# A change to a kernel

A Trainium2 kernel in raw Bass. Each change is traced through the code before it is run; then its result is given, and at the end why.

## The inputs

From the reference program:

~~~python
kernel_name = 'mk_metaformer_d2_conv_nchw512_r4_e2f136'
~~~

The reference program's inputs, by name, type and shape:

~~~text
x: float32 [8, 128, 32, 32]
L0_conv_gn_w: float32 [128]
L0_conv_gn_b: float32 [128]
L0_conv_qkv_w: float32 [384, 128]
L0_conv_qkv_b: float32 [384]
L0_conv_proj_w: float32 [128, 128]
L0_conv_proj_b: float32 [128]
L0_ffn_router_w: float32 [128, 8]
L0_ffn_router_b: float32 [8]
L0_ffn_w1: float32 [8, 128, 256]
L0_ffn_b1: float32 [8, 256]
L0_ffn_wg: float32 [8, 256, 256]
L0_ffn_bg: float32 [8, 256]
L0_ffn_wv: float32 [8, 256, 256]
L0_ffn_bv: float32 [8, 256]
L0_ffn_w2: float32 [8, 256, 128]
L0_ffn_b2: float32 [8, 128]
L1_conv_w_qkv: float32 [384, 128, 1, 1]
L1_conv_w_dw: float32 [384, 1, 5, 5]
L1_conv_w_pw: float32 [384, 8, 1, 1]
L1_conv_w_proj: float32 [128, 256, 1, 1]
L1_conv_bn_gamma: float32 [128]
L1_conv_bn_beta: float32 [128]
L1_conv_bn_mean: float32 [128]
L1_conv_bn_var: float32 [128]
L1_ffn_gate_w: float32 [128, 8]
L1_ffn_w1: float32 [8, 128, 512]
L1_ffn_b1: float32 [8, 512]
L1_ffn_w2: float32 [8, 512, 128]
L1_ffn_b2: float32 [8, 128]
L1_ffn_ln_g: float32 [128]
L1_ffn_ln_b: float32 [128]
~~~

## The kernel

This version passes the check below. Parts that the changes do not touch are left out, as marked.

~~~python
from contextlib import ExitStack
import numpy as np
import concourse.bass as bass
from concourse import mybir
F32 = mybir.dt.float32
BF16 = mybir.dt.bfloat16
ALU = mybir.AluOpType
ACT = mybir.ActivationFunctionType
AX = mybir.AxisListType
C = 128
B = 8
T = 1024
# ... lines 13 to 533 left out
        ones, before = sb("ones", [C, C], BF16), sb("before", [C, C], BF16)
        self.ones, self.before = ones[:], before[:]
# ... lines 536 to 1164 left out
class Banks:
    def __init__(self, sem, banks, order):
        self.filled = [sem(f"bank{n}_filled") for n in banks]
        self.freed = [sem(f"bank{n}_freed") for n in banks]
        self.banks, self.number = banks, {unit: n for n, unit in enumerate(order)}
# ... lines 1170 to 1185 left out
def project_qkv(nc, sb, sem, bank, w, X, planes, bands, vkm0, ksm0, toeplitz, q_dram):
# ... lines 1187 to 1193 left out
    order = []
    for b in range(B + 1):
        if b < B:
            order += [("qkv", b, s, n) for s in range(3) for n in range(2)]
        if b:
            order.append(("vk", b - 1))
        if b < B:
            order += [("kv", b, u) for u in range(4)]
    banks = Banks(sem, (4, 5, 6, 7), order)
# ... lines 1203 to 1349 left out
            normalize(0)
            for b in range(B):
                if b + 1 < B:
                    copy_centred(b + 1)
                turn(b)
                if b:
                    mask(b - 1)
                if b + 1 < B:
                    normalize(b + 1)
            mask(B - 1)
            dve.wait_ge(masked, 2 * B)
def convolve(nc, sb, sem, bank, w, planes, bands, toeplitz):
    out = sb("out", [C, 32, B * SIDE], F32)
    set_done, set_copied, turned = sem("set_done"), sem("set_copied"), sem("turned")
    bands_loaded = [sem(f"bands{r}_loaded") for r in range(SETS)]
    PART = 32 * TAPS * SIDE // SETS
    with nc.Block() as block:
        @block.sync
        def _(sp):
            for s in range(1, 3):
                for r in range(SETS):
                    sp.wait_ge(set_done, (s - 1) * SETS + r + 1)
                    sp.dma_start(bands[:].rearrange("c n x -> c (n x)")[:, r * PART:(r + 1) * PART],
                                 toeplitz[s, :, r * PART:(r + 1) * PART]).then_inc(bands_loaded[r], 16)
            for r in range(SETS):
                sp.wait_ge(bands_loaded[r], 32)
        @block.tensor
        def _(pe):
            for s in range(3):
                for r in range(SETS):
                    done = s * SETS + r
                    if done >= 2:
                        pe.wait_ge(set_copied, done - 1)
                    if s:
                        pe.wait_ge(bands_loaded[r], 16 * s)
                    for dy in DY_ORDER:
                        y0, y1 = max(0, PAD - dy), min(SIDE, SIDE + PAD - dy)
                        for j in range(4):
                            for k in range(4):
                                rows, m = slice(32 * k, 32 * k + 32), 4 * r + j
                                plane = planes[rows, s, m, :].rearrange("x (b y) -> x b y", y=SIDE)
                                sums = bank[32 * j:32 * j + 32, done % 2 * 4 + k, 0:B * SIDE].rearrange("x (b y) -> x b y", y=SIDE)
                                ins = pe.matmul(sums[:, :, y0:y1], bands[rows, m * TAPS + dy, :],
                                                plane[:, :, y0 + dy - PAD:y1 + dy - PAD],
                                                start=(dy == DY_ORDER[0]), stop=(dy == DY_ORDER[-1]))
                    ins.then_inc(set_done, 1)
        @block.scalar
        def _(act):
            for s in range(3):
                for r in range(SETS):
                    done = s * SETS + r
                    act.wait_ge(set_done, done + 1)
                    if s and r == 0:
                        act.wait_ge(turned, B * s)
                    act.activation(out[:, 4 * r:4 * r + 4, :], bank[:, done % 2 * 4:done % 2 * 4 + 4, 0:B * SIDE],
                                   ACT.Copy).then_inc(set_copied, 1)
        @block.vector
        def _(dve):
            for s in range(3):
                dve.wait_ge(set_copied, SETS * (s + 1))
                for b in range(B):
                    dve.transpose(planes[:, s].rearrange("c m n -> c (m n)")[:, b * T:(b + 1) * T]
                                  .rearrange("c (y x) -> c y x", x=SIDE),
                                  out[:, :, b * SIDE:(b + 1) * SIDE].rearrange("x i y -> x y i")).then_inc(turned, 1)
            dve.wait_ge(turned, B * 3)
def attend_and_route(nc, sb, sem, bank, w, X, planes, vkm0, ksm0, q_dram, xd_dram, table, resident, records):
    q0 = sb("q0", [C, 2, T], F32)
    qa = sb("qa", [C, T], F32)
    kT = sb("kT", [C, TC, C], F32)
    vT = sb("vT", [C, TC, C + 1], F32)
    vk = sb("vk", [C, C + 1], F32)
    vkm = sb("vkm", [C, C], F32)
    ksm = sb("ksm", [C, C], F32)
    rd = sb("rd", [C, 4, HALF], F32)
    o = sb("o", [C, 4, HALF], F32)
    yb = sb("yb", [C, 2, HALF], F32)
    inv = sb("inv", [C, 1], F32)
    shift = sb("shift", [C, 1], F32)
    bn_log = sb("bn_log", [C, 1], F32)
    order = [("router", 0)]
# ... lines 1430 to 1442 stand in the diff
            order += [("proj", b - 1, n) for n in range(2)]
    banks = Banks(sem, tuple(range(6)), order)
    turned = Banks(sem, (6, 7), [("turn", b, n) for b in range(B) for n in range(2)])
    def dead(s, first, end):
        return planes[:, s].rearrange("c m n -> c (m n)")[:, first:end]
    rows = [dead(s, 0, 2 * G * ROW).rearrange("t (q k r) -> t q k r", q=G, k=2) for s in (2, 1)]
    blank = dead(2, 3 * T, 3 * T + BLANKS * SQ * ROW).rearrange("t (n r) -> t n r", n=BLANKS)
    wres, bres = resident
    router = sb("router", [C, E], F32)
    scaled_router = sb("scaled_router", [C, E], F32)
    ln_bias = sb("ln_bias", [C, C], F32)
    router_bias = sb("router_bias", [C, G, E], F32)
    stats = sb("stats", [C, G, 6], F32)
    mv = sb("mv", [C, G, 2], F32)
    rs = sb("rs", [C, G], F32)
    rs2 = sb("rs2", [C, G], F32)
    shift1 = sb("shift1", [C, G], F32)
    shift2 = sb("shift2", [C, G], F32)
    scale1 = sb("scale1", [C, G], F32)
    small = {n: sb(n, [C, G, E], F32) for n in
             ("logits", "shifted", "e", "key", "without", "eq2", "key2", "slot", "at")}
    hot = [[sb(f"best{p}", [C, G, E], F32), sb(f"second{p}", [C, G, E], F32)] for p in range(2)]
    per = {n: sb(n, [C, G], F32) for n in ("lmax", "esum", "k1", "l2", "e2", "k2")}
    gates = sb("gates", [C, 2, G, 2], F32)
    place = sb("place", [C, G, 2], F32)
    places = sb("places", [C, 2, G, 2], mybir.dt.uint32)
    mask = sb("mask", [C, 2, G + 1, E], BF16)
    base = sb("base", [C, E], F32)
    count = sb("count", [C, E], F32)
    past = sb("past", [C, E, TOKENS // SLOT], F32)
    tiles = sb("tiles", [C, E], F32)
    ends = sb("ends", [C, E], F32)
    pad = sb("pad", [C, E], F32)
    passed = sb("passed", [C, TILES, E], F32)
    skip = sb("skip", [C, TILES, E], F32)
    ex = sb("ex", [C, TILES], F32)
    un = sb("un", [C, TILES], F32)
    base_i = sb("base_i", [C, E], mybir.dt.int32)
    router_step, router_ready, routing_set = sem("router_step"), sem("router_ready"), sem("routing_set")
    stats_part, stats_ready, stats_logged, rstd_ready = sem("stats_part"), sem("stats_ready"), sem("stats_logged"), sem("rstd_ready")
    affine_step, affine_ready, rows_ready, turn_read = sem("affine_step"), sem("affine_ready"), sem("rows_ready"), sem("turn_read")
    chosen, exp_ready, mask_ready, located, placed = sem("chosen"), sem("exp_ready"), sem("mask_ready"), sem("located"), sem("placed")
    second_exp, gates_ready, row_ends = sem("second_exp"), sem("gates_ready"), sem("row_ends")
    sent, held = [sem("sent0"), sem("sent1")], sem("held")
    planned, blanks_sent, blank_ready, resident_loaded = sem("planned"), sem("blanks_sent"), sem("blank_ready"), sem("resident_loaded")
    SENDS = 16 * 2 * G
    CHOICE, RANK = 14, 6
    def tokens(b):
        return X[:, b * T:(b + 1) * T]
    def chunk(b, q):
        return tokens(b).rearrange("c (t q) -> c q t", q=G)[:, q, :]
    bn_step, bn_ready, ones_set = sem("bn_step"), sem("bn_ready"), sem("ones_set")
    q_loaded, masked, den_logged, rden_ready = [sem("q0_loaded"), sem("q1_loaded")], sem("masked"), sem("den_logged"), sem("rden_ready")
    added = sem("added")
    def half(n):
        return slice(n * HALF, (n + 1) * HALF)
    def conv(s, b, first, end):
        return planes[:, s].rearrange("c m n -> c (m n)")[:, b * T + first:b * T + end]
    with nc.Block() as block:
        @block.sync
        def _(sp):
            for b in range(B):
                if b >= 2:
                    sp.wait_ge(*banks.full(("den", b - 2, 1)))
                sp.dma_start(q0[:, b % 2], q_dram[b]).then_inc(q_loaded[b % 2], 16)
            up, down = records
            for e in range(E):
                for n in range(2):
                    sp.wait_ge(*banks.full(("qa", e, n)))
                sp.dma_start(wres[:, e, 0:4 * C], up[e, :, 0:4 * C]).then_inc(resident_loaded, 16)
                sp.dma_start(wres[:, e, 4 * C:8 * C], down[e, :, 0:4 * C]).then_inc(resident_loaded, 16)
            for e in range(E):
                sp.dma_start(bres[:, e, 0:4], up[e, :, 4 * C:]).then_inc(resident_loaded, 16)
                sp.dma_start(bres[:, e, 4:], down[e, :, 4 * C:]).then_inc(resident_loaded, 16)
            sp.wait_ge(blank_ready, 2)
            for n in range(IDLE):
                sp.dma_start(xd_dram[(E * REGION + n) * SLOT:(E * REGION + n + 1) * SLOT, :]
                             .rearrange("(t q) r -> t (q r)", q=SQ), blank[:, E + n]).then_inc(blanks_sent, 16)
            sp.wait_ge(planned, 1)
            for e in range(E):
# ... lines 1523 to 1528 left out
        def _(pe):
            def fractions(b):
                for i in range(4):
                    m, n = divmod(i, 2)
                    if i == 0:
                        pe.wait_ge(q_loaded[b % 2], b // 2 * 16 + 16)
                    if i == 2:
                        pe.wait_ge(masked, 2 * b + 2)
                        for u in range(2):
                            pe.wait_ge(*banks.emptied(("qa", b, u)))
                    q = (qa if m else q0[:, b % 2])[:, half(n)]
                    for what, top in (("num", vkm if m else vkm0[:, b]), ("den", ksm if m else ksm0[:, b])):
                        unit = (what, b, i)
                        pe.wait_ge(*banks.room(unit))
                        pe.matmul(bank[:, banks.slot(unit), :], top[:] if m else top, q,
                                  start=True, stop=True).then_inc(banks.fills(unit), 1)
            def mix(b):
                for s, what in ((1, "ka"), (2, "va")):
                    for n in range(2):
                        unit = (what, b, n)
                        pe.wait_ge(*banks.room(unit))
                        for q in range(4):
                            c = 4 * n + q
                            ins = pe.matmul(bank[:, banks.slot(unit), q * C:(q + 1) * C], conv(s, b, c * C, (c + 1) * C),
                                            w["c_pw"][:, s * C:(s + 1) * C], start=True, stop=True)
                        ins.then_inc(banks.fills(unit), 1)
                for n in range(2):
                    unit = ("qa", b, n)
                    pe.wait_ge(*banks.room(unit))
                    pe.matmul(bank[:, banks.slot(unit), :], w["c_pw"][:, 0:C], conv(0, b, n * HALF, (n + 1) * HALF),
                              start=True, stop=True).then_inc(banks.fills(unit), 1)
            def products(b):
                unit = ("vk", b)
                pe.wait_ge(*banks.room(unit))
                for what in ("ka", "va"):
                    for n in range(2):
                        pe.wait_ge(*banks.emptied((what, b, n)))
                for c in range(TC):
                    ins = pe.matmul(bank[:, banks.slot(unit), 0:C + 1], kT[:, c, :], vT[:, c, :],
                                    start=(c == 0), stop=(c == TC - 1))
                ins.then_inc(banks.fills(unit), 1)
            def project(b):
                for n in range(2):
                    unit = ("proj", b, n)
                    pe.wait_ge(*banks.room(unit))
                    for m in range(2):
                        pe.wait_ge(*banks.emptied(("num", b, 2 * m + n)))
                        ins = pe.matmul(bank[:, banks.slot(unit), :], w["c_proj"][:, m * C:(m + 1) * C], o[:, 2 * m + n, :],
                                        start=(m == 0), stop=(m == 1))
                    ins.then_inc(banks.fills(unit), 1)
            def center_router():
                pe.wait_ge(router_step, 2)
                pe.matmul(bank[:, banks.slot(("router", 0)), 0:E], w["centre"], scaled_router[:], start=True, stop=True)
                pe.matmul(bank[:, banks.slot(("router", 0)), E:2 * E], ln_bias[:], w["moe1_router"],
                          start=True, stop=True).then_inc(banks.fills(("router", 0)), 1)
            def turn(b):
                pe.wait_ge(added, 2 * b + 2)
                for n in range(2):
                    unit = ("turn", b, n)
                    pe.wait_ge(*turned.room(unit))
                    for u in range(4):
                        ins = pe.transpose(bank[:, turned.slot(unit), u * C:(u + 1) * C], chunk(b, 4 * n + u), w["ident"])
                    ins.then_inc(turned.fills(unit), 1)
            def logits(b):
                unit = ("logits", b)
                pe.wait_ge(router_ready, 1)
                pe.wait_ge(*banks.room(unit))
                for q in range(G):
                    ins = pe.matmul(bank[:, banks.slot(unit), q * E:(q + 1) * E], chunk(b, q), router[:], start=True, stop=True)
                ins.then_inc(banks.fills(unit), 1)
            def ranks(b):
                unit = ("ranks", b)
                pe.wait_ge(*banks.room(unit))
                pe.wait_ge(mask_ready, b + 1)
                slot = banks.slot(unit)
                pe.matmul(bank[:, slot, 0:(G + 1) * E], w.before, mask[:, b % 2].rearrange("t q e -> t (q e)"), start=True, stop=False)
                for d in range(1, G + 1):
                    ins = pe.matmul(bank[:, slot, d * E:(G + 1) * E], w.ones,
                                    mask[:, b % 2, 0:G + 1 - d, :].rearrange("t q e -> t (q e)"), start=False, stop=(d == G))
                ins.then_inc(banks.fills(unit), 1)
            pe.wait_ge(ones_set, 1)
            center_router()
# ... lines 1611 to 1624 stand in the diff
                    project(b - 1)
        @block.scalar
        def _(act):
            load_tables(nc, act, LN_EXP_TABLES)
            act.activation(bn_log[:], w["bn"][:, 3:4], ACT.Ln, bias=w["eps"][:, 1:2]).then_inc(bn_step, 1)
            act.wait_ge(bn_step, 1)
            act.activation(bn_log[:], bn_log[:], ACT.Exp, scale=-0.5).then_inc(bn_step, 1)
            def reciprocals(b):
                for i in range(4):
                    unit = ("den", b, i)
                    act.wait_ge(*banks.full(unit))
                    if b:
                        act.wait_ge(*banks.emptied(("num", b - 1, i)))
                    act.activation(rd[:, i, :], bank[:, banks.slot(unit), :], ACT.Ln, bias=w["eps"][:, 3:4]).then_inc(banks.frees(unit), 1)
                    act.wait_ge(*banks.emptied(unit))
                    act.activation(rd[:, i, :], rd[:, i, :], ACT.Exp, scale=-1.0).then_inc(rden_ready, 1)
            def rectify(b):
                if b:
                    act.wait_ge(*banks.full(("vk", b - 1)))
                    act.wait_ge(*banks.full(("den", b - 1, 3)))
                for n in range(2):
                    unit = ("ka", b, n)
                    act.wait_ge(*banks.full(unit))
                    act.activation(kT[:, 4 * n:4 * n + 4, :].rearrange("t c e -> t (c e)"), bank[:, banks.slot(unit), :],
                                   ACT.Relu).then_inc(banks.frees(unit), 1)
                for n in range(2):
                    unit = ("qa", b, n)
                    act.wait_ge(*banks.full(unit))
                    act.activation(qa[:, half(n)], bank[:, banks.slot(unit), :], ACT.Relu).then_inc(banks.frees(unit), 1)
            def scale(b):
                if b == 0:
                    act.wait_ge(bn_ready, 1)
                for n in range(2):
                    unit = ("proj", b, n)
                    act.wait_ge(*banks.full(unit))
                    if b:
                        act.wait_ge(added, 2 * b - 1 + n)
                    act.activation(yb[:, n, :], bank[:, banks.slot(unit), :], ACT.Identity, scale=inv[:, 0:1],
                                   bias=shift[:, 0:1]).then_inc(banks.frees(unit), 1)
            def rstds(b):
                act.wait_ge(stats_ready, b + 1)
                act.wait_ge(affine_ready, b)
                act.activation(rs[:], mv[:, :, 1], ACT.Ln, bias=w["eps"][:, 1:2]).then_inc(stats_logged, 1)
                act.activation(rs2[:], mv[:, :, 1], ACT.Ln, bias=w["eps"][:, 2:3], scale=1.0 + 1e-5).then_inc(stats_logged, 1)
                act.wait_ge(stats_logged, 2 * b + 1)
                act.activation(rs[:], rs[:], ACT.Exp, scale=-0.5).then_inc(rstd_ready, 1)
                act.wait_ge(stats_logged, 2 * b + 2)
                act.activation(rs2[:], rs2[:], ACT.Exp, scale=-0.5).then_inc(rstd_ready, 1)
            def normalize(b):
                p = b % 2
                if b < 2:
                    for what in ("ka", "va"):
                        act.wait_ge(*banks.full((what, b + 2, 0)))
                        act.wait_ge(*banks.full((what, b + 2, 1)))
                else:
                    act.wait_ge(sent[p], b // 2 * SENDS)
                act.wait_ge(affine_ready, b + 1)
                for q in range(G):
                    source = bank[:, turned.slot(("turn", b, q // 4)), q % 4 * C:(q % 4 + 1) * C]
                    ins = act.activation(rows[p][:, q, :, 0:C], source.unsqueeze(1).to_broadcast([C, 2, C]), ACT.Identity,
                                         scale=rs2[:, q:q + 1], bias=shift2[:, q:q + 1])
                    if q % 4 == 3:
                        ins.then_inc(rows_ready, 1)
            def exponentials(b):
                act.wait_ge(chosen, b * CHOICE + 4)
                act.activation(small["e"][:], small["shifted"][:], ACT.Exp).then_inc(exp_ready, 1)
                act.wait_ge(chosen, b * CHOICE + 9)
                act.activation(per["e2"][:], per["l2"][:], ACT.Exp).then_inc(second_exp, 1)
            for b in range(B + 2):
                if 1 <= b <= B:
                    reciprocals(b - 1)
                if b >= 2:
                    rstds(b - 2)
                if b < B:
# ... lines 1699 to 1707 stand in the diff
            dve.wait_ge(bn_step, 2)
            dve.tensor_tensor(inv[:], w["bn"][:, 0:1], bn_log[:], ALU.mult).then_inc(bn_step, 1)
            dve.wait_ge(bn_step, 3)
            dve.tensor_tensor(shift[:], w["bn"][:, 2:3], inv[:], ALU.mult).then_inc(bn_step, 1)
            dve.wait_ge(bn_step, 4)
            dve.tensor_tensor(shift[:], w["bn"][:, 1:2], shift[:], ALU.subtract).then_inc(bn_ready, 1)
            def divide(b):
                for i in range(4):
                    unit = ("num", b, i)
                    dve.wait_ge(rden_ready, 4 * b + i + 1)
                    if b:
                        dve.wait_ge(*banks.full(("proj", b - 1, i % 2)))
                    dve.tensor_tensor(o[:, i, :], bank[:, banks.slot(unit), :], rd[:, i, :], ALU.mult).then_inc(banks.frees(unit), 1)
            def copy_v(b):
                if b:
                    dve.wait_ge(*banks.full(("vk", b - 1)))
                for n in range(2):
                    unit = ("va", b, n)
                    dve.wait_ge(*banks.full(unit))
                    dve.tensor_copy(vT[:, 4 * n:4 * n + 4, 0:C], bank[:, banks.slot(unit), :]
                                    .rearrange("t (c e) -> t c e", c=4)).then_inc(banks.frees(unit), 1)
            def mask_products(b):
                unit = ("vk", b)
                dve.wait_ge(*banks.full(unit))
                if b:
                    dve.wait_ge(masked, 2 * b)
                    dve.wait_ge(*banks.full(("den", b - 1, 3)))
                dve.tensor_copy(vk[:], bank[:, banks.slot(unit), 0:C + 1]).then_inc(banks.frees(unit), 1)
                dve.wait_ge(*banks.emptied(unit))
                dve.tensor_tensor(vkm[:], vk[:, 0:C], w["heads"], ALU.mult).then_inc(masked, 1)
                dve.tensor_scalar(ksm[:], w["heads"], vk[:, C:C + 1], None, ALU.mult).then_inc(masked, 1)
            def add(b):
                for n in range(2):
                    dve.wait_ge(*banks.emptied(("proj", b, n)))
                    cols = X[:, b * T + n * HALF:b * T + (n + 1) * HALF]
                    dve.tensor_tensor(cols, cols, yb[:, n, :], ALU.add).then_inc(added, 1)
            s, v = small, per
            def wide(a):
                return a.unsqueeze(2).to_broadcast([C, G, E])
            def set_up():
                dve.memset(mask[:, :, G, :], 0.0).then_inc(routing_set, 1)
                dve.tensor_copy(base[:], w["region"]).then_inc(routing_set, 1)
                dve.tensor_scalar(scaled_router[:], w["moe1_router"], w["ln"][:, 0:1], None, ALU.mult).then_inc(router_step, 1)
                dve.tensor_copy(ln_bias[:], w["ln"][:, 1:2].to_broadcast([C, C])).then_inc(router_step, 1)
                unit = ("router", 0)
                dve.wait_ge(*banks.full(unit))
                dve.tensor_copy(router_bias[:], bank[:, banks.slot(unit), E:2 * E].unsqueeze(1).to_broadcast([C, G, E]))
                dve.tensor_copy(router[:], bank[:, banks.slot(unit), 0:E]).then_inc(router_ready, 1)
                dve.wait_ge(router_ready, 1)
                dve.sem_inc(banks.frees(unit), 1)
                dve.wait_ge(routing_set, 2)
            def moments(b):
                if b:
                    dve.wait_ge(affine_ready, b)
                for n in range(2):
                    unit = ("turn", b, n)
                    dve.wait_ge(*turned.full(unit))
                    for u in range(4):
                        dve.bn_stats(stats[:, 4 * n + u, :], bank[:, turned.slot(unit), u * C:(u + 1) * C]).then_inc(stats_part, 1)
                dve.wait_ge(rstd_ready, 2 * b)
                for q in range(G):
                    dve.wait_ge(stats_part, G * b + q + 1)
                    ins = dve.bn_aggr(mv[:, q, :], stats[:, q, :])
                ins.then_inc(stats_ready, 1)
            def affine(b):
                dve.wait_ge(rstd_ready, 2 * b + 2)
                if b:
                    dve.wait_ge(rows_ready, 2 * b)
                dve.tensor_scalar(scale1[:], rs[:], 1.0, None, ALU.add)
                dve.scalar_tensor_tensor(out=shift1[:], in0=mv[:, :, 0], scalar=-1.0, in1=rs[:], op0=ALU.mult, op1=ALU.mult)
                dve.scalar_tensor_tensor(out=shift2[:], in0=mv[:, :, 0], scalar=-1.0, in1=rs2[:], op0=ALU.mult,
                                         op1=ALU.mult).then_inc(affine_ready, 1)
                dve.wait_ge(affine_ready, b + 1)
            def residual(b):
                dve.wait_ge(*banks.full(("logits", b)))
                for n in range(2):
                    unit = ("turn", b, n)
                    dve.wait_ge(rows_ready, 2 * b + n + 1)
                    for u in range(4):
                        q = 4 * n + u
                        ins = dve.tensor_scalar(tokens(b).rearrange("t (q c) -> t q c", q=G)[:, q, :],
                                                bank[:, turned.slot(unit), u * C:(u + 1) * C], scale1[:, q:q + 1], shift1[:, q:q + 1],
                                                ALU.mult, ALU.add)
                    ins.then_inc(turned.frees(unit), 1)
            def choose(b):
                p, done = b % 2, [0]
                def then(ins):
                    ins.then_inc(chosen, 1)
                    done[0] += 1
                    dve.wait_ge(chosen, b * CHOICE + done[0])
                unit = ("logits", b)
                dve.wait_ge(*banks.full(unit))
                ins = dve.tensor_tensor(s["logits"][:], bank[:, banks.slot(unit), 0:G * E].rearrange("t (q e) -> t q e", q=G),
                                        wide(rs2[:]), ALU.mult)
                then(ins)
                dve.sem_inc(banks.frees(unit), 1)
                dve.wait_ge(second_exp, b)
                then(dve.tensor_tensor(s["logits"][:], s["logits"][:], router_bias[:], ALU.add))
                then(dve.tensor_reduce(v["lmax"][:], s["logits"][:], AX.X, ALU.max))
                then(dve.tensor_tensor(s["shifted"][:], s["logits"][:], wide(v["lmax"][:]), ALU.subtract))
                then(dve.scalar_tensor_tensor(out=s["key"][:].rearrange("t q e -> t (q e)"), in0=s["shifted"][:].rearrange("t q e -> t (q e)"),
                                              scalar=0.0, in1=w["firstness"], op0=ALU.is_equal, op1=ALU.mult))
                then(dve.tensor_reduce(v["k1"][:], s["key"][:], AX.X, ALU.max))
                then(dve.tensor_tensor(hot[p][0][:], s["key"][:], wide(v["k1"][:]), ALU.is_equal))
                then(dve.scalar_tensor_tensor(out=s["without"][:], in0=hot[p][0][:], scalar=-1e30, in1=s["shifted"][:],
                                              op0=ALU.mult, op1=ALU.add))
                then(dve.tensor_reduce(v["l2"][:], s["without"][:], AX.X, ALU.max))
                then(dve.tensor_tensor(s["eq2"][:], s["without"][:], wide(v["l2"][:]), ALU.is_equal))
                then(dve.tensor_tensor(s["key2"][:].rearrange("t q e -> t (q e)"), s["eq2"][:].rearrange("t q e -> t (q e)"),
                                       w["firstness"], ALU.mult))
                then(dve.tensor_reduce(v["k2"][:], s["key2"][:], AX.X, ALU.max))
                then(dve.tensor_tensor(hot[p][1][:], s["key2"][:], wide(v["k2"][:]), ALU.is_equal))
                dve.tensor_tensor(mask[:, p, 0:G, :], hot[p][0][:], hot[p][1][:], ALU.add).then_inc(mask_ready, 1)
                dve.wait_ge(exp_ready, b + 1)
                then(dve.tensor_reduce(v["esum"][:], s["e"][:], AX.X, ALU.add))
                assert done[0] == CHOICE
                dve.reciprocal(gates[:, p, :, 0], v["esum"][:]).then_inc(gates_ready, 1)
                dve.wait_ge(gates_ready, 2 * b + 1)
                dve.wait_ge(second_exp, b + 1)
                dve.tensor_tensor(gates[:, p, :, 1], gates[:, p, :, 0], v["e2"][:], ALU.mult).then_inc(gates_ready, 1)
                dve.wait_ge(gates_ready, 2 * b + 2)
                dve.wait_ge(rows_ready, 2 * b + 2)
                dve.tensor_copy(rows[p][:, :, :, C:C + 1], gates[:, p].unsqueeze(3)).then_inc(row_ends, 1)
                dve.tensor_scalar(rows[p][:, :, :, C + 1:C + 2], w["row_ids1"].rearrange("t (q k) -> t q k", q=G).unsqueeze(3),
                                  float(b * T), None, ALU.add).then_inc(row_ends, 1)
            def locate(b):
                p, done = b % 2, [b * RANK]
                def then(ins):
                    ins.then_inc(located, 1)
                    done[0] += 1
                    dve.wait_ge(located, done[0])
                unit = ("ranks", b)
                dve.wait_ge(*banks.full(unit))
                then(dve.tensor_tensor(s["slot"][:], bank[:, banks.slot(unit), 0:G * E].rearrange("t (q e) -> t q e", q=G),
                                       base[:].unsqueeze(1).to_broadcast([C, G, E]), ALU.add))
                then(dve.tensor_tensor(base[:], base[:], bank[:, banks.slot(unit), G * E:(G + 1) * E], ALU.add))
                dve.sem_inc(banks.frees(unit), 1)
                for k in range(2):
                    then(dve.tensor_tensor(s["at"][:], s["slot"][:], hot[p][k][:], ALU.mult))
                    then(dve.tensor_reduce(place[:, :, k:k + 1], s["at"][:], AX.X, ALU.add))
                if b >= 2:
                    dve.wait_ge(sent[p], b // 2 * SENDS)
                dve.tensor_copy(places[:, p], place[:]).then_inc(placed, 1)
                dve.wait_ge(placed, b + 1)
            set_up()
# ... lines 1853 to 1858 stand in the diff
                    copy_v(b)
# ... lines 1860 to 1872 stand in the diff
                ins.then_inc(planned, 1)
                done[0] += 1
                dve.wait_ge(planned, done[0])
            plan(dve.tensor_copy(base_i[:], base[:]))
            plan(dve.tensor_tensor(count[:], base[:], w["region"], ALU.subtract))
            plan(dve.tensor_tensor(past[:], count[:].unsqueeze(2).to_broadcast([C, E, TOKENS // SLOT]),
                                   w["k_tile"].rearrange("t (e k) -> t e k", e=E), ALU.is_gt))
            plan(dve.tensor_reduce(tiles[:], past[:], AX.X, ALU.add))
            plan(dve.tensor_tensor_scan(ends[:], tiles[:], w["zeros"][:, 0:E], 0.0, ALU.add, ALU.add))
            plan(dve.tensor_scalar(pad[:], tiles[:], -1.0, float(REGION), ALU.mult, ALU.add))
            plan(dve.tensor_tensor(passed[:], ends[:].unsqueeze(1).to_broadcast([C, TILES, E]),
                                   w["tile_no"].unsqueeze(2).to_broadcast([C, TILES, E]), ALU.is_le))
            plan(dve.tensor_reduce(ex[:], passed[:], AX.X, ALU.add))
            plan(dve.tensor_tensor(skip[:], passed[:], pad[:].unsqueeze(1).to_broadcast([C, TILES, E]), ALU.mult))
            plan(dve.tensor_reduce(un[:], skip[:], AX.X, ALU.add))
            plan(dve.tensor_tensor(un[:], un[:], w["tile_no"], ALU.add))
            plan(dve.tensor_scalar(table[:, 0, :], ex[:], float(E - 1), None, ALU.min))
            plan(dve.tensor_scalar(table[:, 1, :], un[:], 1.0, None, ALU.mult))
        @block.gpsimd
        def _(pool):
            for b in range(B):
                p = b % 2
                if b == 5:
                    for what in ("ka", "va"):
                        pool.wait_ge(*banks.full((what, B - 1, 0)))
                        pool.wait_ge(*banks.full((what, B - 1, 1)))
                    pool.memset(blank, 0.0).then_inc(blank_ready, 1)
                    pool.wait_ge(blank_ready, 1)
                    pool.tensor_copy(blank.rearrange("t n (q r) -> t (n q) r", q=SQ)[:, :, ROW - 1:ROW],
                                     w["blank_rows"].unsqueeze(2)).then_inc(blank_ready, 1)
                pool.wait_ge(row_ends, 2 * b + 2)
                pool.wait_ge(placed, b + 1)
                pool.sem_inc(held, 1)
                for q in range(G):
                    for k in range(2):
                        pool.indirect_dma_start(xd_dram, bass.IndirectOffsetOnAxis(places[:, p, q, k:k + 1], 0),
                                                rows[p][:, q, k, :], None).then_inc(sent[p], 16)
            for p in range(2):
                pool.wait_ge(sent[p], B // 2 * SENDS)
def metaformer(nc, x_in, columns, weights, to_fold, rest0, rec1, toeplitz, out):
    names = [0]
    def allocator(ctx, make):
        def allocate(name, *args):
            names[0] += 1
            return ctx.enter_context(make(f"{name}_{names[0]}", *args))
        return allocate
    def stage(run, *args):
        signals = []
        def own_sem(name):
            names[0] += 1
            signals.append(nc.alloc_semaphore(name=f"{name}_{names[0]}"))
            return signals[-1]
        with ExitStack() as own:
            run(nc, allocator(own, nc.sbuf_tensor), own_sem, bank, w, *args)
        nc.clear_and_free_semaphores(signals)
        nc.all_engine_barrier()
    parts_dram = nc.dram_tensor("qk_parts", (B, 2, 3, C, T), BF16).ap()
    q_dram = nc.dram_tensor("q_relu", (B, C, T), F32).ap()
    v_dram = nc.dram_tensor("v_turned", (B, C, TC * HEADS * VH), F32).ap()
    xd_dram = [nc.dram_tensor(f"dispatched{n}", (UNITS_XD * SLOT, ROW), F32).ap() for n in range(2)]
    yd_dram = [nc.dram_tensor(f"results{n}", (SPARE + BLANKS * SLOT, C), F32).ap() for n in range(2)]
    with ExitStack() as ctx:
        sb, sem = allocator(ctx, nc.sbuf_tensor), allocator(ctx, nc.semaphore)
        bank = ctx.enter_context(nc.psum_tensor("bank", [C, 8, HALF], F32))
        w = Weights(nc, sb, sem, columns)
        X = sb("X", [C, TOKENS], F32)
        table = sb("table", [C, 2, TILES], mybir.dt.int32)
        stage(load_weights, weights, x_in, X)
        with ExitStack() as own:
            XF = allocator(own, nc.sbuf_tensor)("XF", [C, TOKENS], F32)
            stage(normalize_and_project, X, XF, parts_dram, v_dram)
            stage(attention, X, XF, parts_dram, v_dram)
        with ExitStack() as own:
            resident = (allocator(own, nc.sbuf_tensor)("wres", [C, E, 6 * C], F32),
                        allocator(own, nc.sbuf_tensor)("bres", [C, E, BIASES], F32))
            stage(route, X, 0, xd_dram[0], table, resident, [to_fold, rest0])
            stage(experts, 0, xd_dram[0], yd_dram[0], table, resident)
        stage(combine, X, yd_dram[0], None)
        with ExitStack() as own:
            mine = allocator(own, nc.sbuf_tensor)
# ... lines 1953 to 2046 left out
~~~

## The check

Each version is built for the chip and then run in the instruction-level simulator with its race detector on. The run must end, and the outputs must be finite and agree with the reference within bounds. A version can fail by a data race, a semaphore race, a deadlock, NaN or inf, wrong values, a read of memory that it has not written, or a refusal by the build. The simulator fills memory that was never written with NaN and refuses most reads of bytes that still belong to an earlier tile.

## Change 1, to the kernel above

~~~diff
--- before.py
+++ after.py
@@ -1430,13 +1430,13 @@
     for b in range(B + 3):
         if 1 <= b <= B:
             order += [(what, b - 1, i) for i in range(4) for what in ("num", "den")]
+        if b >= 3:
+            order.append(("ranks", b - 3))
         if b < B:
             order += [("ka", b, n) for n in range(2)] + [("va", b, n) for n in range(2)]
             order += [("qa", b, n) for n in range(2)]
         if 2 <= b < B + 2:
             order.append(("logits", b - 2))
-        if b >= 3:
-            order.append(("ranks", b - 3))
         if b < B:
             order.append(("vk", b))
         if 1 <= b <= B:
@@ -1611,14 +1611,14 @@
             for b in range(B + 3):
                 if 1 <= b <= B:
                     fractions(b - 1)
+                if b >= 3:
+                    ranks(b - 3)
                 if 2 <= b < B + 2:
                     turn(b - 2)
                 if b < B:
                     mix(b)
                 if 2 <= b < B + 2:
                     logits(b - 2)
-                if b >= 3:
-                    ranks(b - 3)
                 if b < B:
                     products(b)
                 if 1 <= b <= B:
@@ -1699,9 +1699,10 @@
                     rectify(b)
                 if b >= 2:
                     normalize(b - 2)
-                    exponentials(b - 2)
                 if 1 <= b <= B:
                     scale(b - 1)
+                if b >= 2:
+                    exponentials(b - 2)
         @block.vector
         def _(dve):
             dve.memset(vT[:, :, C:C + 1], 1.0).then_inc(ones_set, 1)
@@ -1853,6 +1854,8 @@
             for b in range(B + 3):
                 if 1 <= b <= B:
                     divide(b - 1)
+                if b >= 3:
+                    locate(b - 3)
                 if 2 <= b < B + 2:
                     moments(b - 2)
                 if b < B:
@@ -1860,13 +1863,12 @@
                 if 2 <= b < B + 2:
                     affine(b - 2)
                     residual(b - 2)
-                    choose(b - 2)
-                if b >= 3:
-                    locate(b - 3)
                 if b < B:
                     mask_products(b)
                 if 1 <= b <= B:
                     add(b - 1)
+                if 2 <= b < B + 2:
+                    choose(b - 2)
             dve.wait_ge(added, 2 * B)
             done = [0]
             def plan(ins):
~~~

### Trace

1. Hunks in order.
   - `order`: `("ranks", b - 3)` moves from after logits to after num/den. This renumbers the units on banks 0 to 5.
   - PE: `ranks(b - 3)` moves to between `fractions(b - 1)` and `turn(b - 2)`.
   - ACT: `exponentials(b - 2)` moves after `scale(b - 1)`. It touches `e`, `e2`, `exp_ready`, `second_exp`.
   - DVE: `locate(b - 3)` moves to just after `divide(b - 1)`. It touches `slot`, `at`, `base`, `place`, `places`.
   - DVE: `choose(b - 2)` moves to after `add(b - 1)`. It touches `hot`, `mask`, `gates`, row ends and the logits bank.

2. Does PE fill units in `order`'s sequence? A middle trip of the list is num/den ×8, ranks, ka, ka, va, va, qa, qa, logits, vk, proj, proj. PE runs fractions, ranks, turn (banks 6 and 7), mix, logits, products, project. The two agree. `Banks`' methods are left out; its six banks and numbered order are taken as a rotation of six.

3. Ranks at position r reuses num1's bank (r-6), freed by `divide(b - 1)`. Then ka0 takes den1's, ka1 num2's, va0 den2's, va1 num3's, qa0 den3's and qa1 the bank of ranks. Ranks is freed in `locate(b - 3)`, which follows `divide` and waits only for ranks to be full (b<5). Nothing in `locate` needs qa1, so PE proceeds.

4. Logits at n reuses ka0's bank. vk takes ka1's, proj0 va0's, proj1 va1's. In the next trip num0 takes qa0's, den0 qa1's, num1 logits', den1 vk's, num2 proj0's, den2 proj1's. So num1 of the next trip waits for `choose(b - 2)`. Can `choose` be stuck behind it? Before `choose`, DVE needs vk full and proj emptied, and PE fills both before num1. No cycle there.

5. ACT in trip b: reciprocals, rstds, rectify, normalize, scale, exponentials. `add(b - 1)` waits for proj emptied by `scale(b - 1)`. Had ACT kept exponentials first, it would wait on `chosen`, which now comes after `add`; the ACT hunk puts scale first. `scale(b - 1)` waits `added` at 2(b-1)-1+n, met in the preceding trip. Then `exponentials` waits b*CHOICE+4 and +9, while `choose` stops at `exp_ready` only after 13 steps. Both sides advance.

6. Early and late trips. Trip 0: router 0, ka 1,2, va 3,4, qa 5,6, vk 7; qa1 waits for router, freed in `set_up`. Trip 3: `ranks(0)` needs `mask_ready` 1 from `choose(0)` at the end of DVE trip 2. Trip 8: num/den, ranks(5), logits(6), proj; proj0 takes num2's bank, freed by `divide(7)`. Trip 9: ranks(6) takes num3's bank; logits(7) follows. Trip 10: only ranks(7) and locate(7). Each bank it wants was freed earlier.

7. Can the DMA waits close a loop? `locate(b)` for b>=2 waits `sent[p]`, the sends of b-2, which need `placed` b-1 and `row_ends` 2b-2, both issued in earlier trips. `normalize(5)` in trip 7 needs sends 1 and 3. Pool's round 5 waits ka/va of 7, filled in trip 7; their banks are freed by `reciprocals(6)` and `divide(6)`, and qa1 of that mix needs `locate(4)`, which needs sends 0 and 2. `normalize(7)` in trip 9 needs sends of 5, whose `places` come in trip 8.

8. rs2 is now read later by `choose(b - 2)`. Could `rstds(b - 1)` overwrite it? Its `affine_ready` wait alone would permit that. But `act.wait_ge(stats_ready, b + 1)` also needs the next `moments`, issued on DVE after `choose`, whose `then` has waited for the rs2 read to complete. The overwrite is excluded.

9. `hot[p]`, `mask[:, p]`: `choose(b)` runs in trip b+2. `locate(b - 2)` in trip b+1 has waited for ranks full and for both hot reads through `located`. `gates[:, p]` and row ends: `normalize(b)` waited for sends b-2 (or the mix fills when b<2), and `choose` sees `rows_ready` 2b+2. `slot`, `at`, `base` writes are each followed by a `located` wait.

10. `e` and `e2`: the `esum` read is waited through `chosen`, the `e2` read through `gates_ready`, before the next `choose` permits a new write. `yb`: scale waits on `added`. X: `turn(b - 2)` waits `added` at 2(b-2)+2, and residual waits for logits full and `rows_ready`. `logits` reads the same X before residual, as its full wait enforces.

11. PSUM sharing: freed and filled counts on one bank alternate, since each fill waits for room, and `choose` and `locate` increment frees after waiting for their reads. The Trainium skill warns of different engines on one bank at once; the units in flight occupy separate banks. The accumulation group of ranks has its bank alone. The final `base` is complete after `locate(7)`.

12. No fault found. The riskiest access is the delayed rs2 read, closed by the `stats_ready` wait; the riskiest ordering is add before choose, closed by moving exponentials behind scale. The forecast is a pass, with residual doubt in the omitted `Banks` methods.

Verdict before the run: it passes the check (chance of passing: 90 in 100).

### Result

The version passed the check. It also gave the right result on a Trainium2 chip.

## Why change 1 passed

A near version deadlocked:

~~~text
DeadlockException: Deadlock detected!
simulate(): machine quiescent with 18 timeline(s) still parked — deadlock:
  Core 0: DVE waits for ACT, ACT waits for DVE.
  The program has branches, so an instruction said to be still to come may never run.
  Core 0: DVE is stuck at I-16898 (TensorTensor, kernel.py:1743): bank5_freed_290 (Sem121) is 6 and must be >= 7. ACT I-16411 (Activation, kernel.py:1662) would add 1, but comes 3 instructions after I-16406, where ACT is stuck; 18 more instructions would add to it.
  Core 0: ACT is stuck at I-16406 (Activation, kernel.py:1690): chosen_351 (Sem137) is 0 and must be >= 4. DVE I-16902 (TensorTensor, kernel.py:1800) would add 1, but comes 2 ins
~~~

From that version to this one:

~~~diff
--- before.py
+++ after.py
@@ -1700,7 +1700,8 @@
                 if b >= 2:
                     normalize(b - 2)
-                    exponentials(b - 2)
                 if 1 <= b <= B:
                     scale(b - 1)
+                if b >= 2:
+                    exponentials(b - 2)
         @block.vector
         def _(dve):
~~~

The easiest place to break was the ACT and DVE order at the end of a trip. DVE now runs `add(b - 1)` before `choose(b - 2)`, and `add` waits for `banks.emptied(("proj", b, n))`, which `scale` supplies. ACT therefore has to reach `scale(b - 1)` before it blocks in `exponentials(b - 2)` on `act.wait_ge(chosen, b * CHOICE + 4)`. The version after the change has that order.

The near version keeps `exponentials(b - 2)` first. Its message shows `chosen` at 0 where 4 is needed, so this is trip 2 with `exponentials(0)`. DVE is parked at a TensorTensor that needs bank5_freed at 7. By the printed order ("proj", 1, 0) is unit 41: 41 mod 6 is 5, and its release is the seventh there. So the parked instruction is the one in `add(1)`, and the ACT activation still to come is likely the one in `scale(1)`. The message puts it 3 instructions behind the stuck one.

The rule comes from the code's own waits on two in-order instruction streams: each stream's wait precedes the increment that the other needs. The message confirms the cycle.

The trace in hindsight. The forecast was right. Step 5 decided it: it named the cycle that appears if `exponentials` stays before `scale`, and the near version's message shows that cycle. Recounted: ranks reuses num1's bank, 13 `then` calls precede the `exp_ready` wait, and `normalize(7)` needs sends 1, 3 and 5. Steps 2, 3, 4, 6 and 11 rest on the left-out `Banks` methods, taken as a rotation of six. The message's bank 5 and count 7 match that rotation for unit 41, and the pass supports it further. Step 8's closing of the later `rs2` read is sound by the `stats_ready` wait, and the race detector reported nothing.

To carry over. When a block on one engine moves past another that waits for a second engine, list for both streams which wait stands before which increment, and check that the second engine's blocks moved to match.
